# A change to a kernel

A Trainium2 kernel in raw Bass. Each change is traced through the code before it is run; then its result is given, and at the end why.

## The inputs

From the reference program:

~~~python
kernel_name = 'mk_gnn_resnorm_d2_gnn_r8_44e15b'
~~~

The reference program's inputs, by name, type and shape:

~~~text
x: float32 [6250, 128]
src: int32 [100000]
dst: int32 [100000]
edge_type_8: int32 [100000]
L0_gnn_bases: float32 [3, 4, 128, 128]
L0_gnn_comp: float32 [3, 8, 4]
L0_gnn_root: float32 [3, 128, 128]
L0_gnn_bias: float32 [3, 128]
L0_gnn_bn_weight: float32 [2, 128]
L0_gnn_bn_bias: float32 [2, 128]
L1_gnn_W_in: float32 [128, 64]
L1_gnn_b_in: float32 [64]
L1_gnn_W_out: float32 [64, 128]
L1_gnn_b_out: float32 [128]
~~~

## The kernel

This version passes the check below. Parts that the changes do not touch are left out, as marked.

~~~python
from contextlib import ExitStack
import numpy as np
import concourse.bass as bass
from concourse import mybir
ALU = mybir.AluOpType
ACT = mybir.ActivationFunctionType
F32 = mybir.dt.float32
F16 = mybir.dt.float16
BF16 = mybir.dt.bfloat16
I32 = mybir.dt.int32
N, E, D, H = 6250, 100000, 128, 64
R, BASES, LAYERS, HOPS = 8, 4, 3, 3
EPS = 1e-5
BW = 512
NB = -(-N // BW)
NP = NB * BW
NBLK = -(-N // 128)
NROW = NBLK * 128
LAST = N - (NBLK - 1) * 128
EP, EC = 125, 800
assert EP * EC == E
CH = 4
HI = BW // 128
NODST = 1048576.0
NET = -(-E // 128)
NV = NET + NBLK - 1
VB = 7
NVP = CH * -(-NV // CH)
NQ = NVP // CH
NVW = -(-NQ // 2)
NETP = NVP - NBLK + 1
MV = 16
SV = 16
W2 = 256
BANKS = (0, 1, 2, 3)
DG = 8
LAG = 3
COLS = 64 * 128
SU = 16
SH = SU // 2
EMPTY = 2048
NSI = EC // SU
PAD = 8
SORT = 1024
LEVELS = SORT.bit_length() - 1
DUMMIES = NB * (PAD - 1)
CHUNKS = -(-(EC + DUMMIES) // PAD)
LIST_TILES = -(-(E + EP * DUMMIES) // 128)
LT = -(-LIST_TILES // 128)
LIST_ROWS = LT * 128 * 128 // PAD
DST_BITS, LOW_BITS = 13, 9
KEY = 1 << 30
GROUP_BITS, TYPE_BITS = 13, 3
NO_GROUP = 2.0 ** 65
BIG = 4096.0
PLAN = tuple(range(4, 4 + 9 * 10, 10))
NO_DST = (1 << DST_BITS) - 1
NO_KEY = 384.0
CELL_STEP = 64
NCELL = NB * NBLK
PERIOD = 16
NF = (LIST_TILES - 1) // PERIOD
CELLS_UP = 128 * -(-NCELL // 128)
CK = CELLS_UP // 128
NM = LIST_TILES + NCELL - 1
NMP = 4 * -(-NM // 4)
MT = -(-NM // 128)
MW = (512, 512, NMP - 1024)
ROUND = 16
NPK = -(-NM // ROUND)
SEG = NPK * ROUND
NSLOT = NCELL + NF + 4
TRASH = NCELL + NF
DR = 12
SR = 12
KR = 4
HB = 7
HG = NBLK // HB
RING = 4
XR = 4
PARTS = 3 * H
LASTW = 128
assert N - (NB - 1) * BW <= LASTW and NBLK == HB * HG and NF <= NB * HG and NMP <= 1536
assert LAYERS * NQ // 6 >= EC // DG and NV % 2 == 0 and NVP <= 128 * VB
assert EC + DUMMIES <= SORT and N <= NO_DST and BW == 1 << LOW_BITS and NBLK < CELL_STEP
assert R == 1 << TYPE_BITS and N <= 1 << GROUP_BITS and EC % SU == 0 and NBLK <= 64
def build(nc, x, src, dst, etype, bases, comp, root, bias, bn_w, bn_b, w_in, b_in, w_out, b_out, out):
    with ExitStack() as ctx:
        def sb(name, shape, dt=F32):
            return ctx.enter_context(nc.sbuf_tensor(name, shape, dt))
        def sem(name):
            return ctx.enter_context(nc.semaphore(name))
        def dram(name, shape, dt=F32):
            return nc.dram_tensor(name, shape, dt).ap()
        msg_table = dram("msg_table", (NROW * R, D))
        edge_rows = dram("edge_rows", (E, 2))
        visit_rows = dram("visit_rows", (128 * NETP, 3))
        placed_dst = edge_rows[0:E, :]
        key_list = dram("key_list", (LIST_ROWS + EP * CHUNKS, PAD))
        counts_dram = dram("counts", (128, NSLOT * BW), F16)
        inv_sqrt_dram = dram("inv_sqrt", (NROW,))
        xT = sb("xT", [128, NP])
        agg_and = sb("agg_and", [128, COLS + 128])
        cur = sb("cur", [128, NP])
        bufD = sb("bufD", [128, NP])
        bufE = sb("bufE", [128, NP])
        area = sb("area", [128, 7 * 1024])
        visit_src = sb("visit_src", [128, NVP], I32)
        visit_tile = sb("visit_tile", [128, VB], I32)
        visit_pack = sb("visit_pack", [1, NVW], I32)
        edge_area = sb("edge_area", [128, 6 * EC])
        unsorted = sb("unsorted", [1, 1], I32)
        next_dst = sb("next_dst", [EP, 2], I32)
        bases_sb = sb("bases_sb", [128, BASES, D])
        comp_sb = sb("comp_sb", [128, LAYERS * R * BASES])
        root_sb = sb("root_sb", [128, LAYERS, D])
        bias_sb = sb("bias_sb", [128, LAYERS])
        bn_sb = sb("bn_sb", [128, 2, LAYERS - 1])
        w_in_sb = sb("w_in_sb", [128, 2 * H])
        w_out_sb = sb("w_out_sb", [2 * H, D])
        b_in_sb = sb("b_in_sb", [2 * H, 1])
        b_out_sb = sb("b_out_sb", [128, 1])
        iota = sb("iota", [128, BW])
        ends_i = sb("ends_i", [EP, 2], I32)
        ends = sb("ends", [EP, 3])
# ... lines 126 to 148 left out
        first_key = sb("first_key", [128, 3, LT])
        tops = sb("tops", [128, NF])
        extra_f = sb("extra_f", [128, 8, 1])
        extra_i = sb("extra_i", [128, 2, 1], I32)
        extra_at = sb("extra_at", [1, 2, NF], I32)
        tile_of = sb("tile_of", [128, MT], I32)
        carry_pack = sb("carry_pack", [1, NPK], I32)
# ... lines 156 to 161 left out
        def part(buf, at, cols, rows=EP, dt=F32):
            v = buf[0:rows, at:at + cols]
            return v if dt is F32 else v.bitcast(dt)
# ... lines 165 to 186 left out
        same = part(cur, 0, EC)
# ... lines 188 to 195 left out
        AT = 6 * EC
        DHOT = NBLK + 1 + 128
# ... lines 198 to 201 left out
        deg_out = part(bufD, AT + 256, 128, rows=NBLK)
        dst_rel = bufD[:, 0:NMP]
        src_rel = bufD[:, NMP:2 * NMP]
        in_bucket = part(bufE, 0, EC)
        running = part(bufE, EC, EC)
# ... lines 207 to 216 left out
        AT = 64 * CK
        iota_m = cur[:, AT:AT + 1536]
        AT += 1536
        reach = cur[:, AT:AT + 3 * NMP].bitcast(BF16).rearrange("p (k m) -> p k m", m=NMP)
        assert AT + 3 * NMP <= NROW + 256 and CK == 5
        list_rows = cur[:, AT:AT + LT * 128].rearrange("p (j e) -> p j e", e=128)
        spread_keys = cur[:, AT + LT * 128:AT + 2 * LT * 128].rearrange("p (j e) -> p j e", e=128)
        at_most = cur[:, AT + 2 * LT * 128:AT + 3 * LT * 128]
        seg_row, forced_row, flag_row = (bufE[0:1, j * SEG:(j + 1) * SEG] for j in range(3))
        cell_row, tile_row, last_row = (cur[0:1, AT + j * 1536:AT + j * 1536 + n] for j, n in enumerate((SEG, 1536, SEG)))
        assert AT + 3 * 1536 <= NP and AT + LT * 128 <= 2752
        store_at = edge_area[0:1, 2 * EC:2 * EC + NMP].bitcast(I32)
        tile_keys = bufE[:, 0:MT * 128]
        tile_dst = bufE[:, MT * 128:2 * MT * 128]
        dst_hot = bufE[:, 0:DR * 64].bitcast(F16).rearrange("p (r n) -> p r n", r=DR)
        AT = DR * 64
        src_hot = bufE[:, AT:AT + SR * 256].bitcast(F16).rearrange("p (r n) -> p r n", r=SR)
        AT += SR * 256
        kept = bufE[:, AT:AT + KR * 256].bitcast(F16).rearrange("p (r n) -> p r n", r=KR)
        parts = edge_area[:, 0:NBLK * PARTS // 2].bitcast(BF16).rearrange("p (b n) -> p b n", n=PARTS)
        counts_in = area[:, :].bitcast(F16).rearrange("p (s b n) -> p s b n", s=RING, n=BW)
# ... lines 238 to 250 left out
        psum = ctx.enter_context(nc.psum_tensor("psum", [128, 8, 512], F32))
# ... lines 252 to 273 left out
        block_summed, block_carried, block_kept = sem("block_summed"), sem("block_carried"), sem("block_kept")
        block_stored = [sem(f"block_stored{r}") for r in range(KR)]
        degree_ready, degrees = sem("degree_ready"), sem("degrees")
        ends_ready, ends_spread = sem("ends_ready"), sem("ends_spread")
# ... lines 278 to 306 left out
        NXT = -(-NBLK // 4)
        CONSTANTS = 17
        EMPTY_PER = (128 * NETP - E) // 32
        assert 32 * EMPTY_PER == 128 * NETP - E
        EMPTY_OUT = 32
        PARAMS = 8 + LAYERS + 2 * (LAYERS - 1)
        blocks_of = [range(4 * m, min(4 * m + 4, NBLK)) for m in range(NXT)]
        def blocks_built(k, c=0):
            return NM * (NQ * (k - 1) + c) // (2 * NQ)
        def built(k, c):
            return range(blocks_built(k, c), blocks_built(k, c + 1)) if k else range(0)
        def chunk_number(hop, w, g=0):
            return (NB * hop + w) * HG + g
        def extra_of(w, g):
            n = HG * w + g
            return n if n < NF else None
        def cols_of(w):
            return BW if w < NB - 1 else LASTW
        def visits(k, v=0):
            return NV * k + v
        def visit_loads(k, v):
            return 16 * (visits(k, v) // MV + 1)
        def pairs(k, q=0):
            return NV // 2 * k + q
        def degree_batch(k, c):
            n, rest = divmod(NQ * k + c, 6)
            return n if rest == 0 and n < EC // DG else None
        def chunk_of(c):
            return range(CH * c, min(CH * c + CH, NV))
        def pairs_of(c):
            return range(CH // 2 * c, min(CH // 2 * c + CH // 2, NV // 2))
        def pair_column(pack, q):
            by = 6 * (q % 4) - 7
            return ((pack << -by) if by < 0 else (pack >> by)) & (COLS - 128)
        def apart(engine):
            engine.sem_inc(passed, 1)
        block = ctx.enter_context(nc.Block())
        @block.sync
        def _(sp):
            sp.dma_start(bases_sb[:, :, :], bases[0].rearrange("b i o -> i b o")).then_inc(bases_in, 16)
            sp.dma_start(comp_sb[:, :], comp.rearrange("(a l) r b -> a (l r b)", a=1).to_broadcast([128, LAYERS * R * BASES])).then_inc(bases_in, 16)
            sp.dma_start(dst_i, dst.rearrange("(p c) -> p c", p=EP)).then_inc(edges_in, 16)
            sp.dma_start(type_i, etype.rearrange("(p c) -> p c", p=EP)).then_inc(edges_in, 16)
# ... lines 350 to 370 left out
            def table(layer):
                for nb in range(NBLK):
                    n = NBLK * layer + nb
                    sp.wait_ge(table_act, n + 1)
                    if layer:
                        sp.wait_ge(table_dve, NBLK * (layer - 1) + nb + 1)
                    sp.dma_start(msg_table[nb * 128 * R:(nb + 1) * 128 * R, :].rearrange("(p r) d -> p (r d)", r=R),
                                 table_stage[:, n % 4, :]).then_inc(table_out[n % 4], 16)
            def store_blocks(k):
                for m in range(blocks_built(k), blocks_built(k + 1)):
                    sp.wait_ge(block_kept, m + 1)
                    at = sp.value_load(store_at[0:1, m:m + 1], min_val=0, max_val=(NSLOT - 1) * BW)
                    sp.dma_start(counts_dram[:, bass.ds(at, BW)], kept[:, m % KR, :]).then_inc(block_stored[m % KR], 16)
            table(0)
            sp.wait_ge(keys_written, 16 * CHUNKS)
# ... lines 386 to 400 left out
            sp.wait_ge(scale_clear, 1)
            for r in range(KR):
                sp.wait_ge(block_stored[r], 16 * len(range(r, NM, KR)))
            sp.wait_ge(deg_out_s, 16)
            def load_scale():
                sp.dma_start(bufE[0:H, 0:NROW], inv_sqrt_dram.rearrange("(a n) -> a n", a=1).to_broadcast([H, NROW])).then_inc(scale_in, 16)
            load_scale()
            sp.wait_ge(ln_back, NB)
            for hop in range(HOPS):
# ... lines 410 to 412 left out
                for w in range(NB):
                    for g in range(HG):
# ... lines 415 to 421 left out
                        if e is not None:
                            number = NF * hop + e
                            if number >= XR:
                                sp.wait_ge(extras_used, number - XR + 1)
                            sp.dma_start(extra_in[:, number % XR, :], counts_dram[:, (NCELL + e) * BW:(NCELL + e + 1) * BW]).then_inc(extra_read[number % XR], 16)
            for m in range(NXT):
                sp.wait_ge(ln_rows, NB + m + 1)
# ... lines 429 to 437 left out
        def _(pool):
# ... lines 439 to 449 left out
            g.memset(mean_w[:, :], 1.0 / D).then_inc(constants, 1)
            g.iota(iota[:, :], [[1, BW]], base=0, channel_multiplier=0, allow_small_or_imprecise_dtypes=True).then_inc(constants, 1)
            g.iota(iota16[:, :], [[1, BW]], base=0, channel_multiplier=0, allow_small_or_imprecise_dtypes=True).then_inc(constants, 1)
            g.memset(carry16[:, :], 0.0).then_inc(constants, 1)
            g.iota(iota_rows[:, :], [[128, VB]], base=0, channel_multiplier=1, allow_small_or_imprecise_dtypes=True).then_inc(constants, 1)
            g.iota(iota_visit[:, :], [[1, NVP]], base=0, channel_multiplier=0, allow_small_or_imprecise_dtypes=True).then_inc(constants, 1)
            pool.wait_ge(constants, 12)
            for m in (ident, ident16, carry16[:, 128:256]):
# ... lines 458 to 462 left out
            def place_keys():
                for k in range(CHUNKS):
                    g.indirect_dma_start(out=key_list, out_offset=bass.IndirectOffsetOnAxis(ap=key_address[:, k:k + 1], axis=0),
                                         in_=sorted_keys[:, PAD * k:PAD * k + PAD], in_offset=None).then_inc(keys_written, 16)
            def place_dst(n):
                def turn(i, peeled=False):
                    for h in range(2):
                        if not peeled:
                            pool.wait_ge(written_dst[h], 16 * SH * i + 16 * SH * NSI * n)
                        here = slice(h * SH, (h + 1) * SH)
                        g.tensor_copy(stage_addr[:, here], address[:, bass.ds(SU * i + h * SH, SH)]).then_inc(placing, 1)
                        g.tensor_copy(stage_pay[:, here, :], payload[:, bass.ds(SU * i + h * SH, SH), :]).then_inc(placing, 1)
                        pool.wait_ge(placing, 4 * i + 2 * h + 2 + 4 * NSI * n)
                        apart(pool)
                        for c in range(h * SH, (h + 1) * SH):
                            g.indirect_dma_start(out=placed_dst, out_offset=bass.IndirectOffsetOnAxis(ap=stage_addr[:, c:c + 1], axis=0),
                                                 in_=stage_pay[:, c, :], in_offset=None).then_inc(written_dst[h], 16)
# ... lines 480 to 482 left out
            def visit(k):
                if k == 0:
                    pool.wait_ge(visits_ready, 1)
                for v in range(NV):
                    n = visits(k, v)
                    if n >= MV:
                        pool.wait_ge(visit_summed, n - MV + 1)
                    g.indirect_dma_start(out=msg[:, n % MV, :], out_offset=None, in_=msg_table,
                                         in_offset=bass.IndirectOffsetOnAxis(ap=visit_src[:, v:v + 1], axis=0)).then_inc(visit_in[n % MV], 16)
            def load_tiles():
                pool.wait_ge(tiles_planned, 1)
                for j in range(MT):
                    g.indirect_dma_start(out=tile_keys[:, 128 * j:128 * j + 128], out_offset=None,
                                         in_=key_list[0:LIST_ROWS, :].rearrange("(t n) w -> t (n w)", n=128 // PAD),
                                         in_offset=bass.IndirectOffsetOnAxis(ap=tile_of[:, j:j + 1], axis=0)).then_inc(rows_of_tiles_in, 16)
# ... lines 498 to 521 left out
        def _(act):
            a = nc.scalar
            def build(k):
                first, last = blocks_built(k), blocks_built(k + 1)
                for m in range(first, last):
                    act.wait_ge(block_carried, m + 1)
                    if m >= KR:
                        act.wait_ge(block_stored[m % KR], 16 * (m // KR))
                    a.copy(kept[:, m % KR, :], psum[:, 4 + m % 3, :]).then_inc(block_kept, 1)
            def table(layer):
                for nb in range(NBLK):
                    n = NBLK * layer + nb
                    act.wait_ge(table_mm, n + 1)
                    if n >= 4:
                        act.wait_ge(table_out[n % 4], 16 * (n // 4))
                    if layer == 0:
                        a.copy(table_stage[:, n % 4, 512:1024], psum[:, 2 * (n % 3) + 1, :])
                    a.copy(table_stage[:, n % 4, 0:512], psum[:, 2 * (n % 3), :]).then_inc(table_act, 1)
            def root_part(layer):
                for c in range(NB):
                    act.wait_ge(root_mm, NB * layer + c + 1)
                    a.activation(agg[:, chunk[c]], psum[:, c % 6, :], ACT.Identity, bias=bias_sb[:, layer:layer + 1]).then_inc(root_kept, 1)
# ... lines 544 to 569 left out
            def deviations(n, c):
                act.wait_ge(ln_var, NB * n + c + 1)
                bl = blocks_of[c]
                here = slice(bl[0], bl[-1] + 1)
                a.activation(deviation[:, here], node_moments[:, here, 1], ACT.Sqrt, bias=eps[:, 0:1]).then_inc(ln_std, 1)
# ... lines 575 to 603 left out
        def _(pe):
# ... lines 605 to 614 left out
            def src_before():
                pe.wait_ge(hist_ready, 2)
                t.matmul(psum[0:EP, 6, 0:NB], earlier[0:EP, 0:EP], hist[:, 0:NB], start=True, stop=True)
                t.matmul(psum[:, 7, 0:NB], ones[0:EP, :], hist[:, 0:NB], start=True, stop=True).then_inc(base_ready, 1)
            def dst_before():
                pe.wait_ge(hist_ready, 1)
                t.matmul(psum[:, 7, 0:NBLK + 1], ones[0:EP, :], upto_block[:, :], start=True, stop=True)
                t.matmul(psum[0:NBLK - 1, 7, 64:65], upto_block[:, 0:NBLK - 1], ones[0:EP, 0:1], start=True, stop=True).then_inc(base_ready, 1)
            def sum_ranks():
                pe.wait_ge(plan_ready, 1)
                with pe.If(pe.value_load(unsorted[0:1, 0:1], min_val=0, max_val=1)):
                    for number, buckets in ((1, 128), (2, NBLK)):
                        pe.wait_ge(rank_counted, number)
                        t.matmul(psum[0:EP, 6, 0:buckets], earlier[0:EP, 0:EP], rank_counts[:, 0:buckets], start=True, stop=True)
                        t.matmul(psum[:, 7, 0:buckets], ones[0:EP, :], rank_counts[:, 0:buckets], start=True, stop=True).then_inc(rank_summed, 1)
            def spread_blocks():
                pe.wait_ge(blocks_ready, 1)
                half = NVP // 2
                for h in range(2):
                    last = t.matmul(psum[:, 6 + h, 0:half], ones16[0:NBLK - 1, :], reached[:, h * half:(h + 1) * half], start=True, stop=True)
                last.then_inc(blocks_spread, 1)
            def spread_ends():
                pe.wait_ge(ends_ready, 1)
                for j in range(2):
                    last = t.matmul(psum[0:EP, 6, 128 * j:128 * j + EP], ones[0:EP, 0:EP], end_rows[:, j, :], start=True, stop=True)
                last.then_inc(ends_spread, 1)
                pe.wait_ge(shares_ready, 1)
                for j in range(2):
                    for h in range(2):
                        last = t.matmul(psum[0:EP, 7, R * j:R * j + R], end_same[:, 2 * j + h, :], shares[:, 0, h, :], start=h == 0, stop=h == 1)
                last.then_inc(shares_summed, 1)
            def turn_tiles():
                pe.wait_ge(tiles_in, 16 * VB)
                for w in range(3):
                    for j in range(VB):
                        last = t.transpose(psum[:, 2 * w + j // 4, j % 4 * 128:(j % 4 + 1) * 128], runs[:, j, :, w], ident[:, :])
                last.then_inc(tiles_turned, 1)
            def spread_firsts():
                pe.wait_ge(firsts_ready, 1)
                for h, (lo, hi) in enumerate(((0, 4), (4, LT))):
                    last = t.matmul(psum[:, 4 + h, 0:128 * (hi - lo)], ones[:, :], spread_keys[:, lo:hi, :].rearrange("p j e -> p (j e)"), start=True, stop=True)
                last.then_inc(firsts_spread, 1)
            def turn_tops():
                pe.wait_ge(tops_ready, 1)
                t.matmul(psum[0:NF, 6, 0:1], tops[0:1, :], ones[0:1, 0:1], start=True, stop=True).then_inc(tops_turned, 1)
            def spread_row(width, of_cells, of_forced):
                height = [min(128, NCELL - 128 * k) for k in range(CK)]
                for i, w in enumerate(MW):
                    terms = [(of_cells(k)[0:height[k]], reach[0:height[k], k, 512 * i:512 * i + w]) for k in range(CK)] if of_cells else []
                    if of_forced:
                        terms.append((ones16[0:NF, 0:width], reach[0:NF, CK, 512 * i:512 * i + w]))
                    for j, (low, high) in enumerate(terms):
                        last = t.matmul(psum[0:width, 4 + i, 0:w], low, high, start=j == 0, stop=j == len(terms) - 1)
                last.then_inc(rows_spread, 1)
            def spread_dst_row():
                pe.wait_ge(reach_ready, 1)
                spread_row(128, lambda k: tall[:, k, :], False)
            def spread_cell_row():
                pe.wait_ge(rows_taken, 1)
                spread_row(1, lambda k: ones16[:, 0:1], True)
            def spread_forced_row():
                pe.wait_ge(rows_taken, 2)
                spread_row(1, None, True)
            def spread_flag_row():
                pe.wait_ge(rows_taken, 3)
                spread_row(1, lambda k: tall[:, k, 0:1], True)
            def spread_tiles():
                pe.wait_ge(row_ready, 1)
                for j in range(2):
                    t.matmul(psum[0:1, 5, j * NF:(j + 1) * NF], extra_f[0:NF, 6 + j, :], ident[0:NF, 0:NF], start=True, stop=True)
                for j in range(MT):
                    last = t.matmul(psum[:, 4, j:j + 1], tile_row[:, 128 * j:128 * j + 128], ones[0:1, 0:1], start=True, stop=True)
                last.then_inc(tiles_spread, 1)
# ... lines 688 to 702 left out
            def turn_rows_of_tiles():
                pe.wait_ge(rows_decoded, 1)
                pe.wait_ge(root_kept, 2 * NB)
                for h, of in enumerate((tile_dst, tile_keys)):
                    for j in range(MT):
                        last = t.transpose(psum[:, 3 * h + j // 4, j % 4 * 128:(j % 4 + 1) * 128], of[:, 128 * j:128 * j + 128], ident[:, :])
                last.then_inc(rows_of_tiles_turned, 1)
# ... lines 710 to 722 left out
            def root_product(layer, source):
                pe.wait_ge(table_act, NBLK * (layer + 1))
                if layer:
                    pe.wait_ge(table_dve, NBLK * layer)
                for c in range(NB):
                    if c >= 6:
                        pe.wait_ge(root_kept, NB * layer + c - 5)
                    t.matmul(psum[:, c % 6, :], root_sb[:, layer, :], source[:, chunk[c]], start=True, stop=True).then_inc(root_mm, 1)
            def degree(block, low, **flags):
                return t.matmul(psum[0:NBLK, 7, 0:128], block, low, skip_group_check=True, **flags)
            def visit(k):
# ... lines 734 to 736 left out
                def count_block(m):
# ... lines 738 to 746 left out
                    else:
                        by = 7 - m % ROUND
                        column = ((carry[0] << by) if by >= 0 else (carry[0] >> -by)) & 128
                        pe.wait_ge(block_kept, m)
                        last = t.matmul(psum[:, 4 + m % 3, :], carry16[:, bass.ds(column, 128)], kept[:, (m - 1) % KR, :], start=False, stop=True)
                    last.then_inc(block_carried, 1)
                def sums(c):
# ... lines 754 to 778 left out
            def hop_sums(hop):
                flat = parts.rearrange("p b n -> p (b n)")
                pe.wait_ge(parts_ready, HG * (hop + 1))
                for w in range(NB):
# ... lines 783 to 785 left out
                    for g in range(HG):
# ... lines 787 to 795 left out
                        if e is not None:
                            x = NF * hop + e
                            pe.wait_ge(extra_read[x % XR], 16 * (x // XR + 1))
                            if x >= 2:
# ... lines 800 to 805 left out
            def turn_rows(n, c):
                pe.wait_ge(ln_in, NB * n + c + 1)
                if c >= 4:
                    pe.wait_ge(ln_rows, NB * n + c - 3)
                for j, nb in enumerate(blocks_of[c]):
                    last = t.transpose(psum[:, c % 4, j * 128:(j + 1) * 128], agg[:, nb * 128:(nb + 1) * 128], ident[:, :])
                last.then_inc(ln_turned, 1)
            def turn_back(c):
                pe.wait_ge(ln_rows, c + 1)
                if c >= 2:
                    pe.wait_ge(ln_out, c - 1)
                for j in range(len(blocks_of[c])):
                    last = t.transpose(psum[:, 4 + c % 2, j * 128:(j + 1) * 128], sel[:, c % 4, j * 128:(j + 1) * 128], ident[:, :])
                last.then_inc(ln_back, 1)
            def project(c):
                pe.wait_ge(ln_out, c + 1)
                if c >= 2:
                    pe.wait_ge(first_kept, c - 1)
                t.matmul(psum[:, 6 + c % 2, :], w_in_sb[:, :], xT[:, chunk[c]], start=True, stop=True).then_inc(proj_mm, 1)
# ... lines 825 to 875 left out
        def _(dve):
            v = nc.vector
            steps = [0]
            def link(ins):
                steps[0] += 1
                ins.then_inc(dve_step, 1)
                dve.wait_ge(dve_step, steps[0])
# ... lines 883 to 906 left out
            def make_keys():
                keys, spare = unsorted_keys.bitcast(I32), position.bitcast(I32)
                link(v.tensor_scalar(keys[:, 0:EC], src_i, LOW_BITS, LOW_BITS + DST_BITS, ALU.logical_shift_right, ALU.logical_shift_left))
                link(v.tensor_scalar(spare, src_i, BW - 1, KEY, ALU.bitwise_and, ALU.bitwise_or))
                link(v.tensor_tensor(keys[:, 0:EC], keys[:, 0:EC], spare, ALU.bitwise_or))
                link(v.tensor_scalar(spare, dst_i, LOW_BITS, None, ALU.logical_shift_left))
                link(v.tensor_tensor(keys[:, 0:EC], keys[:, 0:EC], spare, ALU.bitwise_or))
            def pad_windows():
# ... lines 915 to 925 left out
                dummies = unsorted_keys[:, EC:EC + DUMMIES]
                link(v.tensor_tensor(missing, iota[0:EP, 0:PAD - 1].unsqueeze(1).to_broadcast(shape), count[0:EP, w13].unsqueeze(2).to_broadcast(shape), ALU.is_ge))
                link(v.tensor_copy(window_i, iota[0:EP, w13].unsqueeze(2).to_broadcast(shape)))
                link(v.tensor_scalar(dummies.bitcast(I32), in_bucket.bitcast(I32)[:, 0:DUMMIES], LOW_BITS + DST_BITS, KEY | NO_DST << LOW_BITS, ALU.logical_shift_left, ALU.bitwise_or))
                link(v.scalar_tensor_tensor(out=dummies, in0=term[:, 0:DUMMIES], scalar=NO_KEY, in1=dummies, op0=ALU.mult, op1=ALU.max))
# ... lines 931 to 934 left out
                def turn_signs(level):
                    run = 1 << (level - 1)
                    if level == 1:
                        turned = frm.rearrange("p (n b r) -> p n b r", b=2, r=2)[:, :, 1, :]
                    elif level == LEVELS:
                        turned = frm.rearrange("p (n b r) -> p n b r", b=2, r=run)[:, :, 1, :]
                    else:
                        turned = frm.rearrange("p (n b r) -> p n b r", b=4, r=run)[:, :, 1:3, :]
                    link(v.tensor_scalar(turned, turned, -1.0, None, ALU.mult))
# ... lines 944 to 951 left out
            def find_addresses():
                dve.wait_ge(base_ready, 2)
                link(v.tensor_copy(totals[:, w13], psum[:, 7, w13]))
                link(v.tensor_tensor_scan(upto[:, w13], ones[:, 0:1].to_broadcast([128, NB]), totals[:, w13], 0.0, ALU.mult, ALU.add))
                link(v.tensor_tensor(offsets[:, w13], upto[:, w13], totals[:, w13], ALU.subtract))
                link(v.tensor_tensor(offsets[0:EP, w13], offsets[0:EP, w13], psum[0:EP, 6, w13], ALU.add))
                link(v.memset(starts[0:EP, 0:1], 0.0))
                link(v.tensor_tensor_scan(starts[0:EP, 1:NB + 1], ones[0:EP, 0:1].to_broadcast([EP, NB]), groups[0:EP, w13], 0.0, ALU.mult, ALU.add))
                link(v.tensor_tensor(offsets[0:EP, w13], offsets[0:EP, w13], starts[0:EP, w13], ALU.subtract))
                link(v.tensor_scalar(offsets[0:EP, NB:NB + 1], iota_rows[0:EP, 0:1], float(CHUNKS), float(LIST_ROWS), ALU.mult, ALU.add))
                link(v.tensor_copy(steps_of[0:EP, 0:1], offsets[0:EP, 0:1]))
                link(v.tensor_tensor(steps_of[0:EP, 1:NB + 1], offsets[0:EP, 1:NB + 1], offsets[0:EP, w13], ALU.subtract))
                shape = [EP, NB + 1, CHUNKS]
                link(v.tensor_tensor(after_start, iota[0:EP, 0:CHUNKS].unsqueeze(1).to_broadcast(shape), starts[0:EP, w14].unsqueeze(2).to_broadcast(shape), ALU.is_ge))
                link(v.tensor_tensor(after_start, after_start, steps_of[0:EP, w14].unsqueeze(2).to_broadcast(shape), ALU.mult))
                found = position[:, 0:CHUNKS]
                link(v.tensor_reduce(found, after_start.rearrange("p w k -> p k w"), mybir.AxisListType.X, ALU.add))
                v.tensor_tensor(key_address, found, iota[0:EP, 0:CHUNKS], ALU.add).then_inc(places_ready, 1)
            def plan_dst():
                dve.wait_ge(base_ready, 1)
                v.tensor_scalar(unsorted[:, :], psum[0:1, 7, NBLK:NBLK + 1], 0.0, None, ALU.is_gt).then_inc(plan_ready, 1)
                nb = NBLK - 1
                link(v.tensor_copy(cuts_i[:, 0, 0:nb], psum[:, 7, 0:nb]))
                link(v.tensor_copy(cuts_i[0:nb, 1, 0:1], psum[0:nb, 7, 64:65]))
            def plan_visits():
# ... lines 977 to 982 left out
                v.tensor_scalar(reached, iota_visit[0:nb, :], column, None, ALU.is_ge).then_inc(blocks_ready, 1)
                link(v.scalar_tensor_tensor(out=row, in0=row_i, scalar=1.0, in1=iota[:, 0:nb], op0=ALU.add, op1=ALU.add))
                passed_blocks, tile_f = visit_row[:, 0, :], visit_row[:, 1, :]
                for j in range(VB):
# ... lines 987 to 1003 left out
            def find_slots(step, buckets, counts, starts, number):
# ... lines 1005 to 1008 left out
                step(v.tensor_copy(starts, psum[0:EP, 7, 0:buckets]))
                step(v.tensor_tensor_scan(counts, ones[0:EP, 0:1].to_broadcast([EP, buckets]), starts, 0.0, ALU.mult, ALU.add))
                step(v.tensor_tensor(starts, counts, starts, ALU.subtract))
                step(v.scalar_tensor_tensor(out=starts, in0=starts, scalar=-1.0, in1=psum[0:EP, 6, 0:buckets], op0=ALU.add, op1=ALU.add))
                for j in range(buckets):
                    step(v.tensor_scalar(in_bucket, bucket_f, float(j), None, ALU.is_equal))
                    step(v.tensor_tensor_scan(running, ones[0:EP, 0:1].to_broadcast([EP, EC]), in_bucket, 0.0, ALU.mult, ALU.add))
                    if j == 0:
                        step(v.tensor_tensor(position, in_bucket, running, ALU.mult))
# ... lines 1018 to 1032 left out
            link(v.tensor_reduce(upto_block[:, NBLK:NBLK + 1], term, mybir.AxisListType.X, ALU.add))
            v.tensor_tensor_scan(upto_block[:, 0:NBLK], ones[0:EP, 0:1].to_broadcast([EP, NBLK]), hist[:, 0:NBLK], 0.0,
                                 ALU.mult, ALU.add).then_inc(hist_ready, 1)
            plan_dst()
# ... lines 1037 to 1039 left out
                def rank_link(ins):
                    ranked[0] += 1
                    ins.then_inc(rank_step, 1)
                    dve.wait_ge(rank_step, ranked[0])
# ... lines 1044 to 1067 left out
            def group_edges():
                keys, spare = ungrouped.bitcast(I32), part(cur, 0, EC, dt=I32)
                dve.wait_ge(x_turned, NXT)
                link(v.tensor_scalar(keys[:, 0:EC], dst_i, GROUP_BITS + TYPE_BITS, KEY, ALU.logical_shift_left, ALU.bitwise_or))
                link(v.tensor_scalar(spare, type_i, GROUP_BITS, None, ALU.logical_shift_left))
                link(v.tensor_tensor(keys[:, 0:EC], keys[:, 0:EC], spare, ALU.bitwise_or))
                link(v.tensor_tensor(keys[:, 0:EC], keys[:, 0:EC], src_i, ALU.bitwise_or))
                link(v.memset(ungrouped[:, EC:SORT], NO_GROUP))
                sort_keys(ungrouped, grouped)
                keys = grouped.bitcast(I32)[:, 0:EC]
                link(v.tensor_scalar(group_i, keys, GROUP_BITS, (1 << 16) - 1, ALU.logical_shift_right, ALU.bitwise_and))
                link(v.tensor_copy(group, group_i))
            def spread_ends():
                for j, at in enumerate((0, EC - 1)):
                    link(v.tensor_scalar(ends_i[:, j:j + 1], group_i[:, at:at + 1], TYPE_BITS, TYPE_BITS, ALU.logical_shift_right, ALU.logical_shift_left))
                link(v.tensor_copy(ends[:, 0:2], ends_i[:, :]))
                for j in range(2):
                    last = v.tensor_scalar(end_rows[:, j, :], ident[0:EP, 0:EP], ends[:, j:j + 1], None, ALU.mult)
                last.then_inc(ends_ready, 1)
                link(v.tensor_tensor(ends[:, 2:3], ends[:, 0:1], ends[:, 1:2], ALU.not_equal))
                for j in range(2):
                    link(v.tensor_scalar(end_groups[:, j, :], iota[0:EP, 0:R], ends[:, j:j + 1], None, ALU.add))
            def find_runs():
                link(v.memset(same[:, 0:1], 0.0))
                link(v.tensor_tensor(same[:, 1:EC], group[:, 1:EC], group[:, 0:EC - 1], ALU.is_equal))
                link(v.tensor_tensor_scan(run_place, same, ones[0:EP, 0:1].to_broadcast([EP, EC]), 0.0, ALU.mult, ALU.add))
                for buf in next_end:
                    link(v.memset(buf[:, EC:1312], BIG))
# ... lines 1096 to 1108 left out
                link(v.tensor_copy(missing, own))
                link(v.tensor_scalar(own[:, 1, :], own[:, 1, :], ends[:, 2:3], None, ALU.mult))
                dve.wait_ge(ends_spread, 1)
                for j in range(2):
                    for h in range(2):
                        last = v.tensor_scalar(end_same[:, 2 * j + h, :], psum[0:EP, 6, 128 * j:128 * j + EP], ends[:, h:h + 1], None, ALU.is_equal)
                last.then_inc(shares_ready, 1)
                dve.wait_ge(shares_ready, 1)
            def decode_edges():
                keys = grouped.bitcast(I32)[:, 0:EC]
                link(v.tensor_scalar(low_i, keys, (1 << GROUP_BITS) - 1, None, ALU.bitwise_and))
                link(v.tensor_scalar(other_i, group_i, R - 1, None, ALU.bitwise_and))
                link(v.scalar_tensor_tensor(out=edge_words[:, :, 0], in0=low_i, scalar=float(R), in1=other_i, op0=ALU.mult, op1=ALU.add))
                link(v.tensor_scalar(other_i, group_i, TYPE_BITS, None, ALU.logical_shift_right))
                link(v.tensor_copy(edge_words[:, :, 1], other_i))
            def find_norms():
                missing = shares[:, 1, :, :]
                dve.wait_ge(shares_summed, 1)
                link(v.tensor_tensor(missing, psum[0:EP, 7, 0:2 * R].rearrange("p (j t) -> p j t", j=2), missing, ALU.subtract))
                link(v.tensor_scalar(missing[:, 1, :], missing[:, 1, :], ends[:, 2:3], None, ALU.mult))
                for j in range(2):
                    for k in range(R):
                        link(v.scalar_tensor_tensor(out=run_place, in0=in_end[:, j, k, :], scalar=missing[:, j, k:k + 1], in1=run_place, op0=ALU.mult, op1=ALU.add))
                v.reciprocal(edge_words[:, :, 2], run_place).then_inc(rows_ready, 1)
            def split_sources():
                link(v.tensor_scalar(group_i, low_i, 7, None, ALU.logical_shift_right))
                link(v.scalar_tensor_tensor(out=src_low, in0=group_i, scalar=-128.0, in1=low_i, op0=ALU.mult, op1=ALU.add))
                link(v.tensor_copy(src_block, group_i))
            group_edges()
            spread_ends()
            find_runs()
            share_ends()
            decode_edges()
            find_norms()
            split_sources()
            number, window, first_of, cell_key, tops_below, tiles_below = (cell_f[:, j, :] for j in range(6))
            whole, shifted = cell_i[:, 0, :], cell_i[:, 1, :]
            cut, extra_steps = tiles_below[:, 0:CK], tiles_below[:, CK:2 * CK]
            least, first_cell = first_key[:, 0, :], first_key[:, 2, :]
            least_i = first_key[:, 1, :].bitcast(I32)
            firsts = psum[:, 4:6, :].rearrange("p b n -> p (b n)")
            cell_of, window_of, forced, extra_window, extra_block = (extra_f[0:NF, j, :] for j in range(5))
            top_i, part_i = extra_i[0:NF, 0, :], extra_i[0:NF, 1, :]
            jump = (1 << DST_BITS) - 128 * (NBLK - 1)
            m = slice(0, NMP)
            by_four = [1, NMP // 4, 4]
            trash = iota[0:1, 0:4].unsqueeze(1).to_broadcast(by_four)
            slot = forced_row[:, m].rearrange("p (n j) -> p n j", j=4)
            def find_firsts():
                dve.wait_ge(x_turned, NXT)
                for k in range(3):
                    link(v.tensor_scalar(iota_m[:, BW * k:BW * k + BW], iota[:, :], float(BW * k), None, ALU.add))
                link(v.tensor_copy(number[:, 0:CK], iota_rows[:, 0:CK]))
                link(v.tensor_scalar(number[:, CK:2 * CK], iota_rows[:, 0:CK], -1.0, 0.0, ALU.add, ALU.max))
                link(v.tensor_scalar(window, number, 1338.0, None, ALU.mult))
                link(v.tensor_copy(whole, window))
                link(v.tensor_scalar(shifted, whole, 16, None, ALU.logical_shift_right))
                link(v.tensor_copy(window, shifted))
                link(v.scalar_tensor_tensor(out=first_of, in0=window, scalar=-float(NBLK), in1=number, op0=ALU.mult, op1=ALU.add))
                link(v.scalar_tensor_tensor(out=cell_key, in0=window, scalar=float(CELL_STEP), in1=first_of, op0=ALU.mult, op1=ALU.add))
                link(v.tensor_scalar(first_of, first_of, 0.0, None, ALU.is_equal))
                dve.wait_ge(list_in, 16)
                link(v.tensor_reduce(least, list_rows, mybir.AxisListType.X, ALU.min))
                link(v.tensor_scalar(least_i, least.bitcast(I32), 16, 1023, ALU.logical_shift_right, ALU.bitwise_and))
                link(v.tensor_copy(first_cell, least_i))
                wide = [128, LT, 128]
                v.tensor_tensor(spread_keys, ident[:, :].unsqueeze(1).to_broadcast(wide), first_cell.unsqueeze(2).to_broadcast(wide), ALU.mult).then_inc(firsts_ready, 1)
            def find_cuts():
                dve.wait_ge(firsts_spread, 1)
                v.tensor_copy(tops[:, :], firsts[:, PERIOD:PERIOD * NF + 1:PERIOD]).then_inc(tops_ready, 1)
                dve.wait_ge(tops_ready, 1)
                for k in range(CK):
                    link(v.tensor_scalar(at_most, firsts[:, 0:LT * 128], cell_key[:, k:k + 1], 0.0, ALU.is_lt, ALU.add, accum_out=tiles_below[:, k:k + 1]))
                for k in range(2 * CK):
                    link(v.tensor_scalar(at_most[:, 0:NF], tops[:, :], cell_key[:, k:k + 1], 0.0, ALU.is_lt, ALU.add, accum_out=tops_below[:, k:k + 1]))
                link(v.tensor_scalar(cut, cut, -1.0, 0.0, ALU.add, ALU.max))
                link(v.tensor_tensor(cut, cut, number[:, 0:CK], ALU.add))
                link(v.tensor_tensor(extra_steps, tops_below[:, CK:2 * CK], tops_below[:, 0:CK], ALU.subtract))
            def find_reach():
                dve.wait_ge(tops_turned, 1)
                link(v.tensor_copy(top_i, psum[0:NF, 6, 0:1]))
                link(v.tensor_scalar(part_i, top_i, 6, None, ALU.logical_shift_right))
                link(v.tensor_scalar(top_i, top_i, CELL_STEP - 1, None, ALU.bitwise_and))
                link(v.tensor_copy(window_of, part_i))
                link(v.tensor_copy(cell_of, top_i))
                link(v.tensor_scalar(cell_of, cell_of, float(NBLK - 1), None, ALU.min))
                link(v.scalar_tensor_tensor(out=cell_of, in0=window_of, scalar=float(NBLK), in1=cell_of, op0=ALU.mult, op1=ALU.add))
                link(v.tensor_scalar(cell_of, cell_of, float(NCELL - 1), None, ALU.min))
                link(v.tensor_scalar(forced, iota_rows[0:NF, 0:1], 1.0, float(PERIOD), ALU.add, ALU.mult))
                link(v.tensor_tensor(forced, forced, cell_of, ALU.add))
                link(v.tensor_scalar(extra_block, cell_of, 1338.0, None, ALU.mult))
                link(v.tensor_copy(top_i, extra_block))
                link(v.tensor_scalar(part_i, top_i, 16, None, ALU.logical_shift_right))
                link(v.tensor_copy(extra_window, part_i))
                link(v.scalar_tensor_tensor(out=extra_block, in0=extra_window, scalar=-float(NBLK), in1=cell_of, op0=ALU.mult, op1=ALU.add))
                link(v.tensor_scalar(extra_f[0:NF, 6, :], extra_block, float(PARTS), None, ALU.mult))
                link(v.tensor_scalar(extra_f[0:NF, 7, :], extra_window, float(BW), None, ALU.mult))
                for k in range(CK):
                    link(v.tensor_scalar(reach[:, k, :], iota_m[:, 0:NMP], cut[:, k:k + 1], None, ALU.is_ge))
                link(v.tensor_scalar(reach[0:NF, CK, :], iota_m[0:NF, 0:NMP], forced, None, ALU.is_ge))
                wide = [128, CK, 128]
                v.tensor_scalar(tall[:, 0:CK, :], first_of[:, 0:CK].unsqueeze(2).to_broadcast(wide), float(jump - 128), 128.0, ALU.mult, ALU.add).then_inc(reach_ready, 1)
            def keep_dst_row():
                dve.wait_ge(rows_spread, 1)
                dve.wait_ge(rows_out, 16)
                for i, w in enumerate(MW):
                    link(v.tensor_scalar(dst_rel[:, BW * i:BW * i + w], psum[:, 4 + i, 0:w], -float(jump), None, ALU.add))
                link(v.memset(seg_row, 0.0))
                v.tensor_copy(tall[:, 0:CK, 0], extra_steps).then_inc(rows_taken, 1)
                dve.wait_ge(rows_taken, 1)
            def keep_row(row, number):
                dve.wait_ge(rows_spread, number)
                for i, w in enumerate(MW):
                    last = v.tensor_copy(row[:, BW * i:BW * i + w], psum[0:1, 4 + i, 0:w])
                last.then_inc(rows_taken, 1)
                dve.wait_ge(rows_taken, number)
            def find_tiles():
                dve.wait_ge(rows_spread, 4)
                for i, w in enumerate(MW):
                    link(v.tensor_scalar(flag_row[:, BW * i:BW * i + w], psum[0:1, 4 + i, 0:w], 0.0, None, ALU.is_gt))
                link(v.tensor_tensor(cell_row[:, m], seg_row[:, m], forced_row[:, m], ALU.subtract))
                link(v.memset(tile_row, 0.0))
                link(v.scalar_tensor_tensor(out=tile_row[:, m], in0=iota_m[0:1, m], scalar=1.0, in1=cell_row[:, m], op0=ALU.add, op1=ALU.subtract))
                v.tensor_scalar(tile_row[:, m], tile_row[:, m], float(LIST_TILES - 1), None, ALU.min).then_inc(row_ready, 1)
                dve.wait_ge(row_ready, 1)
            def find_slots_of_blocks():
                link(v.memset(last_row, 0.0))
                link(v.tensor_tensor(last_row[:, 0:NM - 1], seg_row[:, 0:NM - 1], seg_row[:, 1:NM], ALU.is_lt))
                link(v.memset(last_row[:, NM - 1:NM], 1.0))
                link(v.tensor_tensor(forced_row[:, m], forced_row[:, m], cell_row[:, m], ALU.subtract))
                link(v.scalar_tensor_tensor(out=forced_row[:, m], in0=forced_row[:, m], scalar=float(NCELL), in1=flag_row[:, m], op0=ALU.add, op1=ALU.mult))
                link(v.tensor_tensor(forced_row[:, m], forced_row[:, m], cell_row[:, m], ALU.add))
                link(v.scalar_tensor_tensor(out=slot, in0=slot, scalar=-float(TRASH + 1), in1=trash, op0=ALU.add, op1=ALU.subtract))
                link(v.tensor_tensor(forced_row[:, m], forced_row[:, m], last_row[:, m], ALU.mult))
                link(v.scalar_tensor_tensor(out=slot, in0=slot, scalar=float(TRASH), in1=trash, op0=ALU.add, op1=ALU.add))
                dve.wait_ge(rows_out, 16)
                link(v.tensor_scalar(store_at, forced_row[:, m], float(BW), None, ALU.mult))
            def pack_carries():
                link(v.memset(seg_row, 0.0))
                link(v.tensor_scalar(seg_row[:, 1:NM], last_row[:, 0:NM - 1], 0.0, None, ALU.is_equal))
                by_round = seg_row.rearrange("p (n j) -> p n j", j=ROUND)
                packed = flag_row[:, 0:NPK]
# ... lines 1251 to 1254 left out
                dve.wait_ge(tiles_spread, 1)
                link(v.tensor_copy(extra_at[:, :, :].rearrange("p a n -> p (a n)"), psum[0:1, 5, 0:2 * NF]))
                v.tensor_copy(tile_of[:, :], psum[:, 4, 0:MT]).then_inc(tiles_planned, 1)
                dve.wait_ge(tiles_planned, 1)
                dve.wait_ge(x_kept, NXT)
                link(v.memset(cur[:, N:NP], 0.0))
            def plan_step(c):
# ... lines 1262 to 1271 left out
                elif c == PLAN[5]:
                    link(v.memset(forced_row, 0.0))
                    keep_row(forced_row, 3)
                elif c == PLAN[6]:
                    find_tiles()
# ... lines 1277 to 1313 left out
            def table(layer):
                for nb in range(NBLK):
                    n = NBLK * layer + nb
                    dve.wait_ge(table_mm, n + 1)
                    if n >= 4:
                        dve.wait_ge(table_out[n % 4], 16 * (n // 4))
                    v.tensor_copy(table_stage[:, n % 4, 512:1024], psum[:, 2 * (n % 3) + 1, :]).then_inc(table_dve, 1)
            def visit(k):
# ... lines 1322 to 1326 left out
                def select(c):
                    for at in chunk_of(c):
                        n, q = visits(k, at), at // 2
                        if n >= SV:
                            dve.wait_ge(visit_summed, n - SV + 1)
                        to, low = visit_sel[:, n % SV, :], visit_dst[:, at:at + 1]
                        v.tensor_scalar(to, iota[:, 0:W2], low, norm[:, at:at + 1], ALU.is_equal, ALU.mult).then_inc(visit_ready, 1)
                def spread_sources(c):
                    for m in built(k, c):
                        if m >= SR:
                            dve.wait_ge(block_summed, m - SR + 1)
                        v.tensor_scalar(dst_hot[:, m % DR, :], iota16[:, 0:128], dst_rel[:, m:m + 1], None, ALU.is_equal)
                        v.tensor_scalar(src_hot[:, m % SR, :], iota16[:, :], src_rel[:, m:m + 1], None, ALU.is_equal).then_inc(src_hot_ready, 1)
                def count_degrees(c):
                    batch = degree_batch(k, c)
                    if batch is None:
                        return
                    if batch >= 2:
                        dve.wait_ge(degrees, batch - 1)
                    u, here = degree_hot[:, batch % 2, :, :], slice(DG * batch, DG * batch + DG)
                    for to, high, n in ((u[:, :, 0:NBLK], src_block, NBLK), (u[:, :, NBLK + 1:NBLK + 129], src_low, 128)):
                        last = v.tensor_tensor(to, high[:, here].unsqueeze(2).to_broadcast([EP, DG, n]),
                                               iota16[0:EP, 0:n].unsqueeze(1).to_broadcast([EP, DG, n]), ALU.is_equal)
                    last.then_inc(degree_ready, 1)
                def add(c, pack):
                    banks = BANKS
                    dve.wait_ge(visit_summed, visits(k, chunk_of(c)[-1]) + 1)
                    for q in pairs_of(c):
                        column, at = pair_column(pack, q), q % 2 * W2
                        if pairs(k, q):
                            dve.wait_ge(visit_added, pairs(k, q))
                        to = agg_and[:, bass.ds(column, W2)]
                        v.tensor_tensor(to, to, psum[:, banks[c % len(banks)], at:at + W2], ALU.add).then_inc(visit_added, 1)
# ... lines 1360 to 1373 left out
            def split_parts(hop):
                for m in range(HG):
                    n = HG * hop + m
                    here = slice(m * HB, m * HB + HB)
                    rest_of = rest.rearrange("p (b n) -> p b n", n=H)
                    dve.wait_ge(hop_kept, n + 1)
                    if n:
                        dve.wait_ge(parts_ready, n)
                    v.tensor_tensor(rest_of, psum[:, m, 0:HB * H].rearrange("p (b n) -> p b n", n=H), parts[:, here, 0:H], ALU.subtract).then_inc(rest_ready, 1)
                    dve.wait_ge(hop_low, n + 1)
                    v.tensor_tensor(parts[:, here, 2 * H:3 * H], rest_of, parts[:, here, H:2 * H], ALU.subtract).then_inc(parts_ready, 1)
            def fold(to, high, low, folded):
                link(v.tensor_tensor(to, to, low, ALU.add))
                link(v.tensor_tensor(to, to, high[H:2 * H], ALU.add))
                v.tensor_tensor(to, to, high[0:H], ALU.add).then_inc(folded, 1)
            def hop_folds(hop, to):
                for w in range(NB):
                    at, cols = NB * hop + w, cols_of(w)
                    for g in range(HG):
                        e = extra_of(w, g)
                        if e is not None:
                            x = NF * hop + e
                            column = dve.value_load(extra_at[0:1, 1, e:e + 1], min_val=0, max_val=(NB - 1) * BW)
                            dve.wait_ge(extras_used, x + 1)
# ... lines 1398 to 1401 left out
                    dve.wait_ge(counts_used, chunk_number(hop, w, HG))
                    dve.wait_ge(extras_folded, NF * hop + min(NF, HG * (w + 1)))
                    here = slice(BW * w, BW * w + cols)
                    fold(to[:, here], psum[:, at % 2, 0:cols], psum[H:2 * H, 2 + at % 2, 0:cols], sums_folded)
# ... lines 1406 to 1412 left out
                def find_moments(c):
                    dve.wait_ge(ln_turned, base + c + 1)
                    for j in range(len(blocks_of[c])):
                        last = v.bn_stats(node_stats[:, c % 2, j, :], psum[:, c % 4, j * 128:(j + 1) * 128])
                    link(last)
                    for j, nb in enumerate(blocks_of[c]):
                        last = v.bn_aggr(node_moments[:, nb, :], node_stats[:, c % 2, j, :])
                    last.then_inc(ln_var, 1)
                def scale_rows(c):
                    dve.wait_ge(ln_std, base + c + 1)
                    bl = blocks_of[c]
                    here = deviation[:, bl[0]:bl[-1] + 1]
                    link(v.reciprocal(here, here))
                    if n == 0 and c >= 4:
                        dve.wait_ge(ln_back, c - 3)
                    for j, nb in enumerate(bl):
                        to = sel[:, c % 4, j * 128:(j + 1) * 128] if n == 0 else cur[:, nb * 128:(nb + 1) * 128]
                        last = v.tensor_scalar(to, psum[:, c % 4, j * 128:(j + 1) * 128], node_moments[:, nb, 0:1],
                                               deviation[:, nb:nb + 1], ALU.subtract, ALU.mult)
                    last.then_inc(ln_rows, 1)
# ... lines 1433 to 1493 left out
_INS = ["x", "src", "dst", "edge_type_8", "L0_gnn_bases", "L0_gnn_comp", "L0_gnn_root", "L0_gnn_bias", "L0_gnn_bn_weight",
        "L0_gnn_bn_bias", "L1_gnn_W_in", "L1_gnn_b_in", "L1_gnn_W_out", "L1_gnn_b_out"]
def kernel(**inputs):
    import concourse.bacc as bacc
    from concourse.bass_utils import run_bass_kernel_spmd
    nc = bacc.Bacc("TRN2", target_bir_lowering=False, num_devices=1)
    arrays, args = {}, []
    for name in _INS:
        a = np.ascontiguousarray(inputs[name])
        arrays[f"in_{name}"] = a
        args.append(nc.dram_tensor(f"in_{name}", a.shape, mybir.dt.from_np(a.dtype), kind="ExternalInput").ap())
    args.append(nc.dram_tensor("out", (N, D), F32, kind="ExternalOutput").ap())
    build(nc, *args)
    return run_bass_kernel_spmd(nc, [arrays], core_ids=[0]).results[0]["out"]
~~~

## The check

Each version is built for the chip and then run in the instruction-level simulator with its race detector on. The run must end, and the outputs must be finite and agree with the reference within bounds. A version can fail by a data race, a semaphore race, a deadlock, NaN or inf, wrong values, a read of memory that it has not written, or a refusal by the build. The simulator fills memory that was never written with NaN and refuses most reads of bytes that still belong to an earlier tile. The race detector takes semaphore waits and drains, with what follows from them, as order. Queue order serves between TensorE's matmuls and transposes, except in the row-tile case below; on another engine it does not order a compute instruction's write after an earlier compute instruction's read, whatever the distance. It also counts as data races, when nothing orders them, two engines on one PSUM bank and 32-partition quadrant, reads included; two matmuls from different row tiles of one tiling mode into one bank and quadrant; and two Pool instructions in which different Q7 cores both read or both write the same 16 partitions, the cores being counted from each operand's start partition. A wait on an engine's compute instruction covers its earlier compute instructions. Most reads of SBUF or PSUM bytes last written under another tensor's name are refused, padding included.

## Change 1, to the kernel above

~~~diff
--- before.py
+++ after.py
@@ -73,7 +73,7 @@
 TRASH = NCELL + NF
 DR = 12
 SR = 12
-KR = 4
+KR = 8
 HB = 7
 HG = NBLK // HB
 RING = 4
~~~

### Trace

1. The diff has one hunk, `KR = 4` to `KR = 8`. It reaches:
   - the width of `kept` in `bufE`;
   - the list `block_stored`;
   - the ring index, `m % KR` in ACT `build` and in SP `store_blocks` and `(m - 1) % KR` in `count_block`, with `build`'s guard `m >= KR` and its count `m // KR`;
   - SP's final wait loop over `range(KR)`.

   PSUM banks `4 + m % 3` do not change.

2. Space. `bufE` is `NP` = 13*512 = 6656 words wide. `kept` starts at DR*64 + SR*256 = 768 + 3072 = 3840 and used to end at 4864. It now ends at 3840 + 2048 = 5888. It stays inside `bufE`, and no allocation grows. The printed users of `bufE` are:
   - `tile_keys`/`tile_dst`, up to 3072;
   - the planning rows, up to 3*1520 = 4560;
   - `dst_hot`/`src_hot`, up to 3840;
   - `bufE[0:H, 0:NROW]`, loaded later.

   Lines 207 to 216 and 238 to 250 are left out, so another view in 4864..5888 cannot be excluded or claimed. The scale load comes after `for r in range(KR): sp.wait_ge(block_stored[r], 16 * len(range(r, NM, KR)))`. With NM = 1507, r = 0..2 wait for 189 stores and r = 3..7 for 188, total 3*189 + 5*188 = 1507. All stores are covered.

3. Semaphores. `block_stored` becomes eight semaphores, four more than before. The full total cannot be formed, as declarations are left out, but the growth is small. Each store increments `block_stored[m % KR]` once by 16.

4. Does ACT overwrite a slot still in use? At m = 0..7 there is no store wait, and the slots are fresh. At m = 8 ACT waits `block_stored[0]` >= 16 (store 0 landed). At m = 753 it waits `block_stored[1]` >= 16*94, which is stores 1, 9, .. 745. At m = 1506 it waits slot 2 >= 16*188. One increment of a slot is in flight at a time, so no other store can meet the wait. The PE reader of slot (m-8)%8 is the carry matmul of block m-7; `act.wait_ge(block_carried, m + 1)` puts it before the copy. The SBUF ring closes. The head of `count_block` is left out, but its printed read `kept[(m - 1) % KR, :]` follows `pe.wait_ge(block_kept, m)`.

5. Does the ring order anything besides its own slots? The store writes `counts_dram[:, bass.ds(at, BW)]`, with `at` taken from `store_at`. In `find_slots_of_blocks`, `forced_row` gets -(TRASH+1) - j, is multiplied by `last_row`, then gets TRASH + j. Here j comes from `trash = iota[0:1, 0:4]`, so j = m % 4. A block with `last_row` = 0 therefore goes to slot TRASH + m % 4. TRASH = 637 + 54 = 691 and `NSLOT` = 695, so there are exactly four trash slots, independent of KR.

6. Can blocks m and m+4 both go to trash? `last_row` is 1 only where `seg_row` rises, plus the final block. Cells plus forced breaks give at most about 637 + 54 + 1 = 692 such blocks. At least about 815 of the 1507 blocks go to trash. Each class m % 4 holds at most 377 blocks, so at most 189 could avoid neighbours at distance 4, or 756 over four classes. Since 815 > 756, some pair m, m+4 writes the same 512 columns of `counts_dram` on all 128 partitions. In practice there are many pairs.

7. What orders store m+4 after store m?
   - SP waits only `block_kept` >= m+5.
   - With KR = 4, ACT's copy m+4 had waited `block_stored[m % 4]` >= 16*(m//4 + 1), which is the completion of store m. The chain store m, ACT copy m+4, `block_kept`, store m+4 was closed.
   - With KR = 8, ACT's copy m+4 waits `block_stored[(m+4) % 8]`, satisfied by store m-4. For m < 4 there is no wait at all. Copies m+1..m+3 wait for still earlier stores.
   - PE's chain through `block_carried` and `block_kept` holds no `block_stored` wait.

   Nothing waits for store m before store m+4 issues.

8. Does the SP queue order them? The Trainium skill's DMA page says two DMAs through the same engine and queue are not ordered in completion, and that only the completion semaphore orders them. Left-out SP lines lie outside the printed body of `store_blocks`, so inside one call no further wait exists. The calls cover 753 and 754 blocks, and only four distance-4 pairs cross between them, so the count in step 6 still leaves pairs inside a call. This is a write-write overlap in DRAM.

9. Do the values suffer? The trash slots are not read: hops read cell slots and `(NCELL + e)` with e < NF. Real slots are each written once. The results would stay right, and no wait becomes unreachable, since slot waits name earlier stores only.

10. Forecast: the SBUF ring and the counts hold, but doubling the ring removes the only order between stores four blocks apart into one of four trash slots. This should be reported as a data race on `counts_dram`, ahead of any value check.

Verdict before the run: it fails with a data race (chance of passing: 6 in 100).

### Result

The version failed with a data race.

~~~text
RaceCondition: Single-core race (core 0)
WRITE(counts) without proper synchronization with prior op WRITE(counts) that updates block_stored0 to 16, but this WRITE only waited on block_stored0 >= 0. Both are SDMA packets (numbered per (queue, engine) ring, over the whole run, in the order their producers registered them): prior is packets on HWDGE queue of SP (qSPDynamicHW) engines 0,1,2,3,4,5,6,7,8,9,10,11,12,13,14,15 (#126 on engine 0); current is packets on HWDGE queue of SP (qSPDynamicHW) engines 0,1,2,3,4,5,6,7,8,9,10,11,12,13,14,15 (#130 on engine 0): same ring (engine 0), but no packet from #126 up to (not including) #130 carri [cut]
Prior Instruction I-343 :  SP DMACopy out=[dt.float16@counts_set:R[SP_tmp_341][[355840, 128], [1, 512]], R64[SP_bcreg1_lo:SP_bcreg1_hi]] in=[dt.float16@bufE_set+7680:[[13312, 128], [1, 512]], R64[SP_bcreg1_lo:SP_bcreg1_hi]] queue=qSPDynamicHW mode=Copy oob_is_err=True cce_op=AluOpType.bypass single_packet=False ant_dge_precooked=True  update:S[block_stored0]+=16
Current Instruction I-395 :  SP DMACopy out=[dt.float16@counts_set:R[SP_tmp_393][[355840, 128], [1, 512]], R64[SP_bcreg1_lo:SP_bcreg1_hi]] in=[dt.float16@bufE_set+9728:[[13312, 128], [1, 512]], R64[SP_bcreg1_lo:SP_bcreg1_hi]] queue=qSPDynamicHW mode=Copy oob_is_err=True cce_op=AluOpType.bypass single_packet=False ant_dge_precooked=True  update:S[block_stored4]+=16
~~~

## Trying a fix

Steps 5 to 8 found this. The message pairs store 0 (`block_stored0` to 16, packet #126) with store 4 (`block_stored4`, #130), both writing `counts` with `block_stored0` waited only to 0. Its ring sentence is cut. SP must await store m-4 whatever `KR` is.

~~~diff
--- before.py
+++ after.py
@@ -380,4 +380,6 @@
                 for m in range(blocks_built(k), blocks_built(k + 1)):
                     sp.wait_ge(block_kept, m + 1)
+                    if m >= 4:
+                        sp.wait_ge(block_stored[(m - 4) % KR], 16 * ((m - 4) // KR + 1))
                     at = sp.value_load(store_at[0:1, m:m + 1], min_val=0, max_val=(NSLOT - 1) * BW)
                     sp.dma_start(counts_dram[:, bass.ds(at, BW)], kept[:, m % KR, :]).then_inc(block_stored[m % KR], 16)
~~~

Store m now issues only after store m-4 landed, so each trash slot has one write in flight, across calls too. The awaited count is the slot's full total: its next increment comes from store m+4, behind this wait. Only earlier stores are awaited, so no cycle arises. `kept` stays eight deep. The remaining risk is a left-out view of `bufE` in columns 4864 to 5888, used without order against the new slots; that seems unlikely. Chance of passing: 88 in 100.

The patched version passed the check.

The run confirms that the race is gone and reports no clash over the wider `kept`; the forecast's "seems unlikely" guessed at left-out lines. The patch cures the fault, but also orders pairs in real slots, which need no order. No more than four stores can be in flight, as at `KR` = 4; what is left of the change is that ACT may copy further ahead of them. "SP must await store m-4 whatever `KR` is" is false: at `KR` = 4 ACT's wait suffices, and eight trash slots are another place to mend. The patched version was not run on a chip.

## Why change 1 failed

The deciding rule comes from the Trainium skill's DMA page: within one queue the write of an earlier DMA is not ordered before the write of a later one, and only the full count of the completion semaphore shows that the data has landed. Before the change, ACT's slot wait supplied that order, because the ring was no deeper than the period of the trash slots.

On a chip the writes really are unordered, but the printed reads and the 637-cell, 54-extra layout never reach the trash slots. Results are likely unharmed (not run; some read lines are left out).

The trace in hindsight. The forecast was right. Step 7 decided it, on the basis of steps 5 and 8.

Recounted: NM = 1507, 189 stores for slots 0 to 2 and 188 for the rest, NSLOT = 695, and at least 815 trash blocks. Step 6's 756 is a valid but loose bound, as one class has 376 blocks, giving 755; the pairs remain. Step 6's "on all 128 partitions" is loose: `counts_dram` lies in DRAM, and the two stores share 128 of its rows.

Step 2's "The printed users of `bufE` are" is incomplete: `in_bucket` and `running` also use words 0 to 1600, harmlessly.

Step 7's "holds no `block_stored` wait" rested on the left-out head of `count_block`, and the message supports it. Step 9's account of the hop reads rested partly on left-out SP lines. The patched version's pass shows right values with the trash stores ordered; the values with them unordered stay not run.

To carry over. When a buffer ring is deepened, list what else its reuse wait orders: here a set of DRAM dump slots with a hard-coded period of four had to grow with the ring or get a wait of its own, since the DMA queue does not order two stores to the same bytes.
